# A change to a kernel

A Trainium2 kernel in raw Bass. Each change is traced through the code before it is run; then its result is given, and at the end why.

## The kernel

This version passes the check below. Parts that the changes do not touch are left out, as marked.

~~~python
from contextlib import ExitStack
import concourse.bass as bass
from concourse import mybir
FP32 = mybir.dt.float32
FP32R = mybir.dt.float32r
I32 = mybir.dt.int32
ALU = mybir.AluOpType
ACT = mybir.ActivationFunctionType
AX = mybir.AxisListType
P = 128
def flamingo_block(nc, x, ctx_kv, mask, g_xattn, g_ffn, w1, b1, w2, b2, router_w, router_b, e_w1, e_w2, out):
    B, S, D = x.shape
    KEYS = ctx_kv.shape[1]
    E, _, F2 = e_w1.shape
    F = F2 // 2
    DC = D // P
    NG = S // P
    N = B * S
    NT = N // P
    KB = B * KEYS
    EPS = 1e-5
    SCALE = float(D) ** -0.5
    ROW = D + 2
    MIN_TILES = 3
    PIECES = 3
    PW = F2
    EW = PIECES * PW
    MAXT = NT + MIN_TILES * (E - 1)
# ... lines 29 to 34 stand in the diff
    x_groups = x.rearrange("b (s p) d -> s p b d", p=P)
# ... lines 36 to 41 left out
    with ExitStack() as top:
        def buffers(stack, make):
            return lambda name, shape, dt=FP32: stack.enter_context(make(name, shape, dt))
        sb = buffers(top, nc.sbuf_tensor)
        def sem(name):
            return top.enter_context(nc.semaphore(name))
# ... lines 48 to 50 left out
        ident = sb("ident", [P, P])
        col_of_tile = sb("col_of_tile", [P, COLS])
        tanh_g = sb("tanh_g", [P, 2])
# ... lines 54 to 62 stand in the diff
        x_in = sb1("x_in", [P, XR, B, D])
        x_row = sb1("x_row", [P, 2, B, ROW])
        mask_in = sb1("mask_in", [P, NG, KEYS])
        mask_c = sb1("mask_c", [P, 2, B, KEYS])
        bias_c = sb1("bias_c", [P, KB])
        keys_t = sb1("keys_t", [P, DC, KB])
        values = sb1("values", [KEYS, B, D])
        router_c = sb1("router_c", [P, DC, E])
        router_b_all = sb1("router_b_all", [P, E])
# ... lines 72 to 85 stand in the diff
        prob_sum = sb1("prob_sum", [P, 2, B])
        prob_inv = sb1("prob_inv", [P, 2, B])
# ... lines 88 to 91 left out
        sb0 = buffers(prep, nc.sbuf_tensor)
# ... lines 93 to 102 stand in the diff
        bq_wide = sb0("bq_wide", [P, DC, P])
        router_in = sb0("router_in", [P, DC, E])
# ... lines 105 to 111 stand in the diff
        ones = sbr("ones", [P, P])
        ones_wide = sbr("ones_wide", [P, E * NT])
        slot_iota = sbr("slot_iota", [P, P])
        expert_m8 = sbr("expert_m8", [P, E])
        token_mN = sbr("token_mN", [P, NT])
# ... lines 117 to 120 left out
        first = sbr("first", [P, NT])
        gate = sbr("gate", [P, NT])
# ... lines 123 to 126 left out
        tiles_f = sbr("tiles_f", [P, E])
        bounds = sbr("bounds", [P, E + 1])
# ... lines 129 to 139 stand in the diff
        ps_p = ps1("ps_p", [P, 512])
        ps_o = ps1("ps_o", [P, 2, D])
        ps_l = ps1("ps_l", [P, 512])
# ... lines 143 to 160 left out
        py = ps2("py", [P, HALF])
# ... lines 162 to 164 left out
        misc_loaded = sem("misc_loaded")
        x_loaded = [sem(f"x_loaded{i}") for i in range(XR)]
        rows_stored = [sem(f"rows_stored{i}") for i in range(2)]
        piece_loaded = sem("piece_loaded")
        consts_ready = sem("consts_ready")
        tanh_ready = sem("tanh_ready")
        prep_pe = sem("prep_pe")
        prep_sb = sem("prep_sb")
        prep_dve = sem("prep_dve")
# ... lines 174 to 184 stand in the diff
        probs_ready = sem("probs_ready")
# ... lines 186 to 200 left out
        onehot_ready = sem("onehot_ready")
# ... lines 202 to 208 stand in the diff
        tables_ready = sem("tables_ready")
        w_hi_ready = sem("w_hi_ready")
        w_ready = sem("w_ready")
# ... lines 212 to 217 left out
        xlo_ready = sem("xlo_ready")
        up_psum = [sem(f"up_psum{j}") for j in range(2)]
        silu_ready = [sem(f"silu_ready{j}") for j in range(2)]
        hidden_ready = [sem(f"hidden_ready{j}") for j in range(2)]
        ht_psum = [sem(f"ht_psum{j}") for j in range(2)]
        hhi_ready = [sem(f"hhi_ready{j}") for j in range(2)]
        hlo_ready = [sem(f"hlo_ready{j}") for j in range(2)]
# ... lines 225 to 231 stand in the diff
        block = top.enter_context(nc.Block())
        @block.sync
        def _(sp):
            sp.dma_start(ctx_in[:], ctx_kv.rearrange("b k d -> k b d")).then_inc(proj_loaded, 16)
            sp.dma_start(w1_in[:], w1.rearrange("(c p) d -> p c d", p=P)).then_inc(proj_loaded, 16)
            sp.dma_start(w2_in[:], w2.rearrange("(c p) d -> p c d", p=P)).then_inc(proj_loaded, 16)
            with nc.allow_non_contiguous_dma(reason="small vectors"):
                sp.dma_start(b1_in[:], b1.rearrange("(c p) -> p c", p=P)).then_inc(proj_loaded, 16)
# ... lines 240 to 270 left out
        def _(pool):
            step = [0]
            def link(instruction):
                step[0] += 1
                instruction.then_inc(pool_step, 1)
                pool.wait_ge(pool_step, step[0])
            link(nc.gpsimd.memset(ident[:], 0.0))
            nc.gpsimd.affine_select(out=ident[:], in_=ident[:], compare_op=ALU.not_equal, fill=1.0, base=0,
# ... lines 279 to 302 stand in the diff
                                        in1=mask_in[:, g:g + 1, :].to_broadcast([P, B, KEYS]),
                                        op=ALU.add).then_inc(mask_c_ready, 1)
# ... lines 305 to 311 stand in the diff
            def low0(c):
# ... lines 313 to 316 left out
                if c % 2:
                    lo.then_inc(w_ready, 1)
# ... lines 319 to 334 left out
            nc.gpsimd.affine_select(out=before[:], in_=before[:], compare_op=ALU.is_gt, fill=0.0, base=0,
# ... lines 336 to 341 stand in the diff
                           channel_multiplier=1, allow_small_or_imprecise_dtypes=True)
            nc.gpsimd.iota(col_of_tile[:], [[1, COLS]], base=0, channel_multiplier=0,
# ... lines 344 to 361 stand in the diff
            def gather(t, now):
                nc.gpsimd.tensor_copy(idx_now[:, 0:1], idx_gather[:, bass.ds(t, 1)]).then_inc(idx_now_ready, 1)
                pool.wait_ge(idx_now_ready, now + 1)
                pool.indirect_dma_start(x_sorted[:], None, rows, bass.IndirectOffsetOnAxis(ap=idx_now[:, 0:1], axis=0),
                                        bounds_check=last_row(t), oob_is_err=False).then_inc(gathered, 16)
            def scatter(t, now):
                pool.wait_ge(out_ready, t + 2)
# ... lines 369 to 384 left out
        def _(act):
# ... lines 386 to 414 stand in the diff
                    act.wait_ge(attn_psum, 2 * g)
                nc.scalar.copy(probs_t[:], ps_p[0:KEYS, :]).then_inc(pt_ready, 1)
# ... lines 417 to 423 left out
            def softmax(g):
# ... lines 425 to 429 left out
                for b in range(B):
                    last = nc.scalar.activation(probs[:, r, b], masked[:, b], ACT.Exp, bias=neg_max[:, r, b:b + 1],
                                                accum_out=prob_sum[:, r, b:b + 1])
# ... lines 433 to 439 stand in the diff
                    copy_x1t(i - 3)
                if i - 1 < NG:
                    softmax(i - 1)
                if i - 1 < N_CHUNK:
# ... lines 444 to 451 stand in the diff
                nc.scalar.copy(xt_hi[:], px[:, 0:D].rearrange("p (k n) -> p k n", k=DC)).then_inc(xhi_ready, 1)
            def residual_copy(t):
                act.wait_ge(gathered, t * 16 + 16)
                act.wait_ge(gathered, t * 16 + 16)
                nc.scalar.copy(residual[:, bass.ds((t & (RES - 1)) * D, D)], x_sorted[:, 0:D]).then_inc(res_ready, 1)
            def gate_half(t, j, start):
                act.wait_ge(up_psum[j], t + 1)
                if not start:
                    act.wait_ge(hidden_ready[j], t)
                nc.scalar.activation(silu[:, j], pa[j][:], ACT.Silu).then_inc(silu_ready[j], 1)
# ... lines 462 to 468 stand in the diff
            def tile(t, start):
                gate_half(t, 0, start)
                residual_copy(t + 1)
                act.wait_ge(up_psum[1], t + 1)
# ... lines 473 to 484 stand in the diff
                h_high(t, 1, start)
            tile(0, True)
            with act.Fori(1, total) as t:
                tile(t, False)
# ... lines 489 to 516 stand in the diff
                for b in range(B):
                    last = nc.vector.bn_stats(bn1[:, r, b], x_in[:, g % XR, b])
# ... lines 519 to 525 stand in the diff
            def mask_and_max(g):
                r = g % 2
                dve.wait_ge(scores_psum, g + 1)
# ... lines 529 to 536 stand in the diff
                r = g % 2
# ... lines 538 to 563 left out
            def keep_logits(g):
                dve.wait_ge(logits_psum, g + 1)
# ... lines 566 to 571 stand in the diff
                if 0 <= i - 2 < NG:
# ... lines 573 to 582 left out
            def link(instruction):
                step[0] += 1
                instruction.then_inc(route_step, 1)
                dve.wait_ge(route_step, step[0])
# ... lines 587 to 627 left out
            link(nc.vector.tensor_copy(pos_i[:, 0], first[:]))
            nc.vector.tensor_scalar(pos_i[:, 1], pos_i[:, 0], 7, None, ALU.arith_shift_right)
# ... lines 630 to 665 stand in the diff
                if not (isinstance(t, int) and t == 0):
                    dve.wait_ge(xt_psum, t)
                nc.vector.tensor_scalar(x_norm[:], x_sorted[:, 0:D], x_sorted[:, D + 1:D + 2], x_sorted[:, D:D + 1],
                                        ALU.mult, ALU.subtract).then_inc(xnorm_ready, 1)
# ... lines 670 to 673 left out
            def multiply(t, j, start):
# ... lines 675 to 677 left out
                nc.vector.tensor_tensor(out=hidden[:, j], in0=pg[j][:], in1=silu[:, j], op=ALU.mult
                                        ).then_inc(hidden_ready[j], 1)
            def h_low(t, j):
                dve.wait_ge(hhi_ready[j], t + 1)
                nc.vector.tensor_tensor(out=ht_lo[:, j], in0=ph[j][:], in1=ht_hi[:, j].bitcast(FP32),
                                        op=ALU.subtract).then_inc(hlo_ready[j], 1)
# ... lines 684 to 690 stand in the diff
            def tile(t, start):
# ... lines 692 to 694 left out
                multiply(t, 1, start)
# ... lines 696 to 702 stand in the diff
                    dve.wait_ge(w_hi_ready, piece + (N_CHUNK - PIECES + 1))
                    nc.vector.tensor_tensor(out=w_lo[:, bass.ds(slot + src, PW)], in0=staging[:, bass.ds(src, PW)],
                                            in1=w_hi[:, bass.ds(slot + src, PW)].bitcast(FP32),
                                            op=ALU.subtract).then_inc(w_ready, 1)
                h_low(t, 1)
            dve.sem_inc(out_ready, 1)
# ... lines 709 to 716 left out
        def _(pe):
# ... lines 718 to 729 stand in the diff
                                               ident[0:KEYS, 0:KEYS])
            last.then_inc(prep_pe, 1)
# ... lines 732 to 776 stand in the diff
# ... lines 777 to 780 left out
            def transpose_x1(g):
# ... lines 782 to 784 left out
                for k in range(DC):
                    for b in range(B):
                        last = nc.tensor.transpose(ps_x[k][:, b * P:(b + 1) * P], x_row[:, g % 2, b, k * P:(k + 1) * P],
# ... lines 788 to 799 stand in the diff
# ... lines 800 to 806 left out
            def route_logits(g):
# ... lines 808 to 810 left out
                for b in range(B):
                    for k in range(DC):
# ... lines 813 to 823 stand in the diff
# ... lines 824 to 833 left out
            pe.wait_ge(consts_ready, 3)
# ... lines 835 to 861 stand in the diff
                        for w in ws:
                            for ps, col in ((pa[j], j * HALF), (pg[j], F + j * HALF)):
                                last = mm(ps[:], xt[:, k], w[:, bass.ds(slot + (k * PW + col), HALF)], start=n == 0,
                                          stop=n == 3 * DC - 1)
                            n += 1
                last.then_inc(up_psum[j], 1)
            def transpose_h(t, j, start=False):
                pe.wait_ge(hidden_ready[j], t + 1)
                if j == 0 and not start:
                    pe.wait_ge(hlo_ready[0], t)
                for c in range(HC):
# ... lines 873 to 881 stand in the diff
                        for w in ws:
                            last = mm(py[:, 0:D], ht[:, j, c * P:(c + 1) * P],
                                      w[:, bass.ds(slot + (DC * PW + (j * HC + c) * D), D)],
# ... lines 885 to 914 stand in the diff
# ... lines 915 to 928 left out
~~~

## The check

Each version is built for the chip and then run in the instruction-level simulator with its race detector on. The run must end, and the outputs must be finite and agree with the reference within bounds. A version can fail by a data race, a semaphore race, a deadlock, NaN or inf, wrong values, a read of memory that it has not written, or a refusal by the build. The simulator fills memory that was never written with NaN and refuses most reads of bytes that still belong to an earlier tile. The race detector takes semaphore waits and drains, with what follows from them, as order. Queue order serves between TensorE's matmuls and transposes, except in the row-tile case below; on another engine it does not order a compute instruction's write after an earlier compute instruction's read, whatever the distance. It also counts as data races, when nothing orders them, two engines on one PSUM bank and 32-partition quadrant, reads included; two matmuls from different row tiles of one tiling mode into one bank and quadrant; and two Pool instructions in which different Q7 cores both read or both write the same 16 partitions, the cores being counted from each operand's start partition. A wait on an engine's compute instruction covers its earlier compute instructions. Most reads of SBUF or PSUM bytes last written under another tensor's name are refused, padding included.

## Change 1, to the kernel above

~~~diff
--- before.py
+++ after.py
@@ -29,6 +29,7 @@
     COLS = MAXT + 1
     HALF = 512
     HC = HALF // P
+    HOT = 8
     RES = 4
     XR = 4
     assert DC == 2 and F == 2 * HALF and (F // P) * D == PW and D * F2 == DC * P * PW
@@ -54,9 +55,8 @@
         idx_gather = sb("idx_gather", [P, COLS], I32)
         idx_scatter = sb("idx_scatter", [P, COLS], I32)
         gate_sorted = sb("gate_sorted", [P, COLS])
-        last_sorted = sb("last_sorted", [1, 1], I32)
-        tile_expert = sb("tile_expert", [1, COLS], I32)
-        tile_piece = sb("tile_piece", [1, COLS], I32)
+        tables = sb("tables", [4, P], I32)
+        tile_expert, tile_first, tile_piece, last_sorted = (tables[r:r + 1, :] for r in range(4))
         part1 = ExitStack()
         sb1 = buffers(part1, nc.sbuf_tensor)
         ps1 = buffers(part1, nc.psum_tensor)
@@ -72,14 +72,12 @@
         bn1 = sb1("bn1", [P, 2, B, 6])
         mv1 = sb1("mv1", [P, 2, B, 2])
         rstd1 = sb1("rstd1", [P, 2, B])
-        mr1 = sb1("mr1", [P, 2, B])
         bn2 = sb1("bn2", [P, 2, B, 6])
         mv2 = sb1("mv2", [P, 2, B, 2])
         rstd2 = sb1("rstd2", [P, NG, B])
         var_eps = sb1("var_eps", [P, 2, 2, B])
         minus_half = sb1("minus_half", [P, B])
-        q = sb1("q", [P, B, D])
-        q_t = sb1("q_t", [P, DC, B * P])
+        x_t = sb1("x_t", [P, DC, B * P])
         masked = sb1("masked", [P, B, KEYS])
         neg_max = sb1("neg_max", [P, 2, B])
         probs = sb1("probs", [P, 2, B, KEYS])
@@ -93,10 +91,12 @@
         ctx_in = sb0("ctx_in", [KEYS, B, D])
         w1_in = sb0("w1_in", [P, DC, D])
         w2_in = sb0("w2_in", [P, DC, D])
-        w1_t = sb0("w1_t", [P, DC, D])
+        w1_mean = sb0("w1_mean", [P, 2, DC])
+        w1_c = sb0("w1_c", [P, DC, D])
         w2_t = sb0("w2_t", [P, DC, D])
         ctx_t = sb0("ctx_t", [P, DC, KB])
-        h_t = sb0("h_t", [P, DC, KB])
+        m_t = sb0("m_t", [P, DC, D])
+        m_c = sb0("m_c", [P, DC, D])
         b1_in = sb0("b1_in", [P, DC])
         b2_in = sb0("b2_in", [P, DC])
         bq = sb0("bq", [P, DC])
@@ -105,7 +105,6 @@
         mean_of = sb0("mean_of", [P, P])
         gates_in = sb0("gates_in", [P, 2])
         kp_t = sb0("kp_t", [P, DC, KB])
-        u_t = sb0("u_t", [P, DC, KB])
         prep.close()
         sbr = buffers(part1, nc.sbuf_tensor)
         before = sbr("before", [P, P])
@@ -129,11 +128,13 @@
         shift = sbr("shift", [P, E])
         pos_i = sbr("pos_i", [P, 3, NT], I32)
         pos_f = sbr("pos_f", [P, 2, NT])
-        slot_hot = sbr("slot_hot", [P, 8, P])
-        tile_hot = sbr("tile_hot", [P, 8, 2 * COLS])
-        tab_a = sbr("tab_a", [1, COLS, E])
-        tab_b = sbr("tab_b", [1, COLS, E])
-        tab_e = sbr("tab_e", [1, 4, COLS])
+        slot_hot = x_in[:].rearrange("p r b d -> p (r b d)").rearrange("p (t s) -> p t s", s=P)
+        tile_eq = sbr("tile_eq", [P, HOT, COLS])
+        tile_hot = sbr("tile_hot", [P, NT, 2, COLS])
+        part_iota = sbr("part_iota", [P, 1])
+        tab_w = sbr("tab_w", [P, 2, E])
+        tab_k = sbr("tab_k", [P, 3])
+        tab = sbr("tab", [P, 4])
         ps_q = [ps1(f"ps_q{k}", [P, B * P]) for k in range(DC)]
         ps_x = [ps1(f"ps_x{k}", [P, B * P]) for k in range(DC)]
         ps_s = ps1("ps_s", [P, 512])
@@ -174,11 +175,15 @@
         bn1_ready = sem("bn1_ready")
         mv1_ready = sem("mv1_ready")
         pool_step = sem("pool_step")
-        q_ready = sem("q_ready")
+        rstd1_ready = sem("rstd1_ready")
+        mt_ready = sem("mt_ready")
+        bias_ready = sem("bias_ready")
+        tab_ready = sem("tab_ready")
+        tab_psum = sem("tab_psum")
         rstd2_ready = sem("rstd2_ready")
         mask_c_ready = sem("mask_c_ready")
-        qt_psum = sem("qt_psum")
-        qt_ready = sem("qt_ready")
+        xt1_psum = sem("xt1_psum")
+        xt1_ready = sem("xt1_ready")
         scores_psum = sem("scores_psum")
         masked_ready = sem("masked_ready")
         max_ready = sem("max_ready")
@@ -202,7 +207,9 @@
         ranks_psum = sem("ranks_psum")
         pos_ready = sem("pos_ready")
         gate_ready = sem("gate_ready")
-        slot_hot_ready = sem("slot_hot_ready")
+        act_distance = sem("act_distance")
+        act_slot_hot = sem("act_slot_hot")
+        pool_slot_hot = sem("pool_slot_hot")
         tile_hot_ready = sem("tile_hot_ready")
         lists_step = sem("lists_step")
         lists_ready = sem("lists_ready")
@@ -225,7 +232,6 @@
         down_psum = [sem(f"down_psum{j}") for j in range(2)]
         out_ready = sem("out_ready")
         scattered = sem("scattered")
-        HOT = 4
         NB = NT // HOT
         W_CHUNK = PW // 2
         N_CHUNK = PIECES * PW // W_CHUNK
@@ -279,24 +285,18 @@
                                     pattern=[[-1, P]], channel_multiplier=1).then_inc(consts_ready, 1)
             nc.gpsimd.memset(mean_of[:], 1.0 / D)
             nc.gpsimd.memset(minus_half[:], -0.5).then_inc(consts_ready, 1)
-            def rstd_of(variance, tmp, result):
-                link(nc.gpsimd.tensor_scalar(tmp, variance, EPS, None, ALU.add))
-                link(nc.gpsimd.tensor_tensor(out=result, in0=tmp, in1=minus_half[:], op=ALU.pow))
             def norm1(g):
                 r = g % 2
                 pool.wait_ge(mv1_ready, g + 1)
-                rstd_of(mv1[:, r, :, 1], var_eps[:, 0, r], rstd1[:, r])
-                link(nc.gpsimd.tensor_tensor(out=mr1[:, r], in0=mv1[:, r, :, 0], in1=rstd1[:, r], op=ALU.mult))
-                if g:
-                    pool.wait_ge(qt_psum, g)
-                for b in range(B):
-                    last = nc.gpsimd.tensor_scalar(q[:, b], x_in[:, g % XR, b], rstd1[:, r, b:b + 1],
-                                                   mr1[:, r, b:b + 1], ALU.mult, ALU.subtract)
-                last.then_inc(q_ready, 1)
+                if g >= 2:
+                    pool.wait_ge(masked_ready, g - 1)
+                link(nc.gpsimd.tensor_scalar(var_eps[:, 0, r], mv1[:, r, :, 1], EPS, None, ALU.add))
+                nc.gpsimd.tensor_tensor(out=rstd1[:, r], in0=var_eps[:, 0, r], in1=minus_half[:],
+                                        op=ALU.pow).then_inc(rstd1_ready, 1)
             def mask1(g):
                 if g == 0:
                     pool.wait_ge(misc_loaded, 80)
-                    pool.wait_ge(prep_sb, 12)
+                    pool.wait_ge(bias_ready, 1)
                 if g >= 2:
                     pool.wait_ge(masked_ready, g - 1)
                 nc.gpsimd.tensor_tensor(out=mask_c[:, g % 2], in0=bias_c[:].rearrange("p (b k) -> p b k", b=B),
@@ -305,7 +305,8 @@
             def norm2(g):
                 r = g % 2
                 pool.wait_ge(mv2_ready, g + 1)
-                rstd_of(mv2[:, r, :, 1], var_eps[:, 1, r], rstd2[:, g])
+                link(nc.gpsimd.tensor_scalar(var_eps[:, 1, r], mv2[:, r, :, 1], EPS, None, ALU.add))
+                link(nc.gpsimd.tensor_tensor(out=rstd2[:, g], in0=var_eps[:, 1, r], in1=minus_half[:], op=ALU.pow))
                 nc.gpsimd.tensor_copy(x_row[:, r, :, D + 1], rstd2[:, g])
                 nc.gpsimd.tensor_tensor(out=x_row[:, r, :, D], in0=mv2[:, r, :, 0], in1=rstd2[:, g],
                                         op=ALU.mult).then_inc(rstd2_ready, 1)
@@ -336,6 +337,7 @@
                                     pattern=[[1, P]], channel_multiplier=-1)
             nc.gpsimd.memset(ones[:], 1.0)
             nc.gpsimd.memset(ones_wide[:], 1.0)
+            nc.gpsimd.iota(part_iota[:], [[0, 1]], base=0, channel_multiplier=1, allow_small_or_imprecise_dtypes=True)
             nc.gpsimd.iota(slot_iota[:], [[1, P]], base=0, channel_multiplier=0, allow_small_or_imprecise_dtypes=True)
             nc.gpsimd.iota(expert_m8[:], [[1, E]], base=-E, channel_multiplier=0, allow_small_or_imprecise_dtypes=True)
             nc.gpsimd.iota(token_mN[:].rearrange("p (g b) -> p g b", b=B), [[P, NG], [S, B]], base=-N,
@@ -344,18 +346,14 @@
                            allow_small_or_imprecise_dtypes=True).then_inc(consts_ready, 1)
             pool.wait_ge(pos_ready, 1)
             pool.wait_ge(consts_ready, 3)
-            for n in range(NB):
-                if n >= 2:
-                    pool.wait_ge(lists_step, n - 1)
-                for t in range(n * HOT, (n + 1) * HOT):
-                    last = nc.gpsimd.tensor_scalar(slot_hot[:, t % 8], slot_iota[:], pos_f[:, 1, t:t + 1], None,
-                                                   ALU.is_equal)
-                last.then_inc(slot_hot_ready, 1)
+            for t in range((NB - 1) * HOT, NT):
+                last = nc.gpsimd.tensor_scalar(slot_hot[:, t], slot_iota[:], pos_f[:, 1, t:t + 1], None, ALU.is_equal)
+            last.then_inc(pool_slot_hot, 1)
             pool.wait_ge(lists_ready, 2)
             pool.wait_ge(tables_ready, 1)
             for i in range(2):
                 pool.wait_ge(rows_stored[i], 16 * (NG // 2))
-            last_tile = pool.value_load(last_sorted[0:1, 0:1], min_val=E * MIN_TILES - 1, max_val=MAXT - 1)
+            last_tile = pool.value_load(last_sorted[:, 0:1], min_val=E * MIN_TILES - 1, max_val=MAXT - 1)
             total = pool.snap(last_tile + 1)
             def last_row(t):
                 return N - 1 if isinstance(t, int) else pool.snap((t >> 6) + (N - 1))
@@ -386,29 +384,28 @@
             act.wait_ge(misc_loaded, 80)
             nc.scalar.activation(tanh_g[:], gates_in[:], ACT.Tanh).then_inc(tanh_ready, 1)
             act.wait_ge(prep_pe, 1)
-            nc.scalar.copy(w1_t[:], ps_q[0][:].rearrange("p (c d) -> p c d", c=DC)).then_inc(prep_sb, 1)
-            act.wait_ge(prep_pe, 3)
+            nc.scalar.copy(w2_t[:], ps_q[0][:].rearrange("p (c d) -> p c d", c=DC)).then_inc(prep_sb, 1)
+            act.wait_ge(prep_pe, 2)
             nc.scalar.copy(ctx_t[:, 0], ps_x[0][:, 0:KB]).then_inc(prep_sb, 1)
-            act.wait_ge(prep_pe, 5)
-            nc.scalar.activation(h_t[:, 0], ps_s[:, 0:KB], ACT.Identity, bias=b1_in[:, 0:1]).then_inc(prep_sb, 1)
+            act.wait_ge(prep_pe, 4)
+            nc.scalar.copy(m_t[:], ps_p[:].rearrange("p (c d) -> p c d", c=DC)).then_inc(mt_ready, 1)
             act.wait_ge(prep_pe, 6)
-            nc.scalar.activation(kp_t[:, 0], ps_q[0][:, 0:KB], ACT.Identity, bias=b2_in[:, 0:1]).then_inc(prep_sb, 1)
+            act.wait_ge(prep_dve, 4)
+            nc.scalar.activation(kp_t[:, 0], ps_q[0][:, 0:KB], ACT.Identity, bias=bq[:, 0:1]).then_inc(prep_sb, 1)
             act.wait_ge(prep_pe, 8)
-            nc.scalar.copy(u_t[:, 0], ps_x[0][:, 0:KB]).then_inc(prep_sb, 1)
-            act.wait_ge(prep_pe, 9)
-            nc.scalar.mul(keys_t[:, 0], ps_s[:, 0:KB], SCALE).then_inc(prep_sb, 1)
+            nc.scalar.mul(keys_t[:, 0], ps_x[0][:, 0:KB], SCALE).then_inc(prep_sb, 1)
             def high0(c):
                 if c % 2 == 0:
                     act.wait_ge(piece_loaded, 16 * (c // 2 + 1))
                 at = slice(c * W_CHUNK, (c + 1) * W_CHUNK)
                 nc.scalar.copy(w_hi[:, at], staging[:, at]).then_inc(w_hi_ready, 1)
-            def copy_qt(g):
-                act.wait_ge(qt_psum, g + 1)
+            def copy_xt(g):
+                act.wait_ge(xt1_psum, g + 1)
                 if g:
                     act.wait_ge(scores_psum, g)
                 for k in range(DC):
-                    last = nc.scalar.copy(q_t[:, k], ps_q[k][:])
-                last.then_inc(qt_ready, 1)
+                    last = nc.scalar.copy(x_t[:, k], ps_q[k][:])
+                last.then_inc(xt1_ready, 1)
             def copy_pt(g):
                 act.wait_ge(pt_psum, g + 1)
                 if g:
@@ -433,7 +430,7 @@
                 last.then_inc(probs_ready, 1)
             for i in range(1, NG + 3):
                 if i - 1 < NG:
-                    copy_qt(i - 1)
+                    copy_xt(i - 1)
                 if 0 <= i - 2 < NG:
                     copy_pt(i - 2)
                 if 0 <= i - 3 < NG:
@@ -444,8 +441,19 @@
                     high0(i - 1)
             act.wait_ge(centered, 1)
             nc.scalar.activation(work_b[:], work_b[:], ACT.Exp).then_inc(gate_exp, 1)
+            act.wait_ge(pos_ready, 1)
+            act.wait_ge(consts_ready, 3)
+            for n in range(1, NB - 1):
+                for t in range(n * HOT, (n + 1) * HOT):
+                    last = nc.scalar.activation(slot_hot[:, t], slot_iota[:], ACT.Abs, bias=pos_f[:, 1, t:t + 1], scale=-1.0)
+                last.then_inc(act_distance, 1)
+                act.wait_ge(act_distance, n)
+                batch = slot_hot[:, n * HOT:(n + 1) * HOT]
+                nc.scalar.activation(batch, batch, ACT.Relu, bias=ones[:, 0:1], scale=-1.0).then_inc(act_slot_hot, 1)
+            act.wait_ge(tab_psum, 1)
+            nc.scalar.copy(tables[:], ps_l[0:4, 0:P]).then_inc(tables_ready, 1)
             act.wait_ge(tables_ready, 1)
-            last_tile = act.value_load(last_sorted[0:1, 0:1], min_val=E * MIN_TILES - 1, max_val=MAXT - 1)
+            last_tile = act.value_load(last_sorted[:, 0:1], min_val=E * MIN_TILES - 1, max_val=MAXT - 1)
             total = act.snap(last_tile + 1)
             def x_high(t):
                 act.wait_ge(xt_psum, t + 1)
@@ -462,7 +470,7 @@
             def h_high(t, j, start):
                 act.wait_ge(ht_psum[j], t + 1)
                 if not start:
-                    act.wait_ge(down_psum[j], t)
+                    act.wait_ge(down_psum[j], t + j)
                 nc.scalar.copy(ht_hi[:, j], ph[j][:]).then_inc(hhi_ready[j], 1)
             residual_copy(0)
             x_high(0)
@@ -473,12 +481,12 @@
                 x_high(t + 1)
                 gate_half(t, 1, start)
                 h_high(t, 0, start)
-                piece = act.value_load(tile_piece[0:1, bass.ds(t, 1)], min_val=0, max_val=E * PIECES - 1)
+                piece = act.value_load(tile_piece[:, bass.ds(t, 1)], min_val=0, max_val=E * PIECES - 1)
                 with act.If(piece > 0):
                     slot = ((piece // PIECES) & 1) * EW
                     src = (piece % PIECES) * PW
-                    if not start:
-                        act.wait_ge(down_psum[1], t)
+                    first = act.value_load(tile_first[:, bass.ds(t, 1)], min_val=0, max_val=MAXT)
+                    act.wait_ge(down_psum[1], first + 1)
                     act.wait_ge(piece_loaded, (piece + 1) * 16)
                     act.wait_ge(piece_loaded, (piece + 1) * 16)
                     nc.scalar.copy(w_hi[:, bass.ds(slot + src, PW)], staging[:, bass.ds(src, PW)]).then_inc(w_hi_ready, 1)
@@ -489,28 +497,33 @@
         @block.vector
         def _(dve):
             dve.wait_ge(proj_loaded, 80)
+            nc.vector.tensor_reduce(w1_mean[:, 0], w1_in[:], AX.X, ALU.add).then_inc(prep_dve, 1)
+            dve.wait_ge(prep_dve, 1)
+            nc.vector.tensor_scalar(w1_mean[:, 1], w1_mean[:, 0], 1.0 / D, None, ALU.mult).then_inc(prep_dve, 1)
+            dve.wait_ge(prep_dve, 2)
+            nc.vector.tensor_tensor(out=w1_c[:], in0=w1_in[:], in1=w1_mean[:, 1].unsqueeze(2).to_broadcast([P, DC, D]),
+                                    op=ALU.subtract).then_inc(prep_dve, 1)
             dve.wait_ge(prep_pe, 2)
-            nc.vector.tensor_copy(w2_t[:], ps_q[1][:].rearrange("p (c d) -> p c d", c=DC)).then_inc(prep_sb, 1)
-            dve.wait_ge(prep_pe, 3)
             nc.vector.tensor_copy(ctx_t[:, 1], ps_x[1][:, 0:KB]).then_inc(prep_sb, 1)
-            dve.wait_ge(prep_pe, 5)
-            nc.vector.tensor_scalar(h_t[:, 1], ps_p[:, 0:KB], b1_in[:, 1:2], None, ALU.add).then_inc(prep_sb, 1)
-            nc.vector.tensor_tensor(out=bq[:], in0=ps_l[:, 0:DC], in1=b2_in[:], op=ALU.add).then_inc(prep_dve, 1)
-            dve.wait_ge(prep_dve, 1)
-            nc.vector.tensor_copy(bq_wide[:], bq[:].unsqueeze(2).to_broadcast([P, DC, P])).then_inc(prep_dve, 1)
-            dve.wait_ge(prep_pe, 6)
-            nc.vector.tensor_scalar(kp_t[:, 1], ps_q[1][:, 0:KB], b2_in[:, 1:2], None, ALU.add).then_inc(prep_sb, 1)
-            dve.wait_ge(prep_pe, 8)
-            nc.vector.tensor_copy(u_t[:, 1], ps_x[1][:, 0:KB]).then_inc(prep_sb, 1)
-            dve.wait_ge(prep_pe, 9)
-            nc.vector.tensor_scalar(bias_c[:], ps_o[:].rearrange("p a d -> p (a d)")[:, 0:KB], SCALE, None, ALU.mult)
-            nc.vector.tensor_scalar(keys_t[:, 1], ps_p[:, 0:KB], SCALE, None, ALU.mult).then_inc(prep_sb, 1)
             dve.wait_ge(tanh_ready, 1)
             nc.vector.tensor_scalar(values[:], ctx_in[:], tanh_g[0:KEYS, 0:1], None, ALU.mult)
-            dve.wait_ge(misc_loaded, 80)
+            dve.wait_ge(prep_pe, 3)
             nc.vector.tensor_tensor(out=router_c[:], in0=router_in[:],
-                                    in1=ps_l[:, 64:64 + E].unsqueeze(1).to_broadcast([P, DC, E]),
-                                    op=ALU.subtract).then_inc(prep_dve, 1)
+                                    in1=ps_o[:, 1, 0:E].unsqueeze(1).to_broadcast([P, DC, E]), op=ALU.subtract)
+            dve.wait_ge(prep_pe, 4)
+            nc.vector.tensor_tensor(out=bq[:], in0=ps_l[:, 0:DC], in1=b2_in[:], op=ALU.add).then_inc(prep_dve, 1)
+            dve.wait_ge(prep_dve, 4)
+            nc.vector.tensor_copy(bq_wide[:], bq[:].unsqueeze(2).to_broadcast([P, DC, P])).then_inc(prep_dve, 1)
+            dve.wait_ge(prep_pe, 5)
+            nc.vector.tensor_copy(m_c[:], ps_s[:].rearrange("p (c d) -> p c d", c=DC)).then_inc(prep_sb, 1)
+            dve.wait_ge(prep_pe, 6)
+            nc.vector.tensor_scalar(kp_t[:, 1], ps_q[1][:, 0:KB], bq[:, 1:2], None, ALU.add).then_inc(prep_sb, 1)
+            def last_of_preparation():
+                dve.wait_ge(prep_pe, 7)
+                nc.vector.tensor_scalar(bias_c[:], ps_o[:].rearrange("p a d -> p (a d)")[:, 0:KB], SCALE, None,
+                                        ALU.mult).then_inc(bias_ready, 1)
+                dve.wait_ge(prep_pe, 8)
+                nc.vector.tensor_scalar(keys_t[:, 1], ps_x[1][:, 0:KB], SCALE, None, ALU.mult).then_inc(prep_sb, 1)
             def stats1(g):
                 r = g % 2
                 dve.wait_ge(x_loaded[g % XR], 16 * (g // XR + 1))
@@ -519,7 +532,7 @@
                 last.then_inc(bn1_ready, 1)
                 dve.wait_ge(bn1_ready, g + 1)
                 if g >= 2:
-                    dve.wait_ge(q_ready, g - 1)
+                    dve.wait_ge(rstd1_ready, g - 1)
                 for b in range(B):
                     last = nc.vector.bn_aggr(mv1[:, r, b], bn1[:, r, b])
                 last.then_inc(mv1_ready, 1)
@@ -529,8 +542,12 @@
                 dve.wait_ge(mask_c_ready, g + 1)
                 if g:
                     dve.wait_ge(probs_ready, g)
-                nc.vector.tensor_tensor(out=masked[:], in0=ps_s[:, 0:KB].rearrange("p (b k) -> p b k", b=B),
-                                        in1=mask_c[:, r], op=ALU.add).then_inc(masked_ready, 1)
+                dve.wait_ge(rstd1_ready, g + 1)
+                for b in range(B):
+                    last = nc.vector.scalar_tensor_tensor(out=masked[:, b], in0=ps_s[:, b * KEYS:(b + 1) * KEYS],
+                                                          scalar=rstd1[:, r, b:b + 1], in1=mask_c[:, r, b],
+                                                          op0=ALU.mult, op1=ALU.add)
+                last.then_inc(masked_ready, 1)
                 dve.wait_ge(masked_ready, g + 1)
                 nc.vector.tensor_reduce(neg_max[:, r], masked[:], AX.X, ALU.max, negate=True).then_inc(max_ready, 1)
             def invert_sums(g):
@@ -566,6 +583,7 @@
                 nc.vector.tensor_copy(logits[:, g * B:(g + 1) * B], ps_l[:, 0:B * E].rearrange("p (b e) -> p b e", b=B)
                                       ).then_inc(logits_ready, 1)
             stats1(0)
+            last_of_preparation()
             for i in range(1, NG + 3):
                 if i - 1 < NG:
                     mask_and_max(i - 1)
@@ -630,36 +648,40 @@
             link(nc.vector.tensor_scalar(pos_i[:, 2], pos_i[:, 0], P - 1, None, ALU.bitwise_and))
             nc.vector.tensor_copy(pos_f[:], pos_i[:, 1:3]).then_inc(pos_ready, 1)
             dve.wait_ge(pos_ready, 1)
+            link(nc.vector.tensor_scalar(tab_w[:, 0], bounds[:, 0:E], part_iota[:], None, ALU.is_le))
+            link(nc.vector.tensor_tensor(out=tab_w[:, 1], in0=tab_w[:, 0], in1=bounds[:, 0:E], op=ALU.mult))
+            nc.vector.tensor_reduce(tab_k[:, 0:1], tab_w[:, 0], AX.X, ALU.add)
+            link(nc.vector.tensor_reduce(tab[:, 1:2], tab_w[:, 1], AX.X, ALU.max))
+            link(nc.vector.tensor_tensor(out=tab_k[:, 1:2], in0=part_iota[:], in1=tab[:, 1:2], op=ALU.subtract))
+            link(nc.vector.scalar_tensor_tensor(out=tab_k[:, 2:3], in0=tab_k[:, 0:1], scalar=float(PIECES),
+                                                in1=tab_k[:, 1:2], op0=ALU.mult, op1=ALU.add))
+            link(nc.vector.scalar_tensor_tensor(out=tab_k[:, 2:3], in0=tab_k[:, 1:2], scalar=float(PIECES),
+                                                in1=tab_k[:, 2:3], op0=ALU.is_lt, op1=ALU.mult))
+            nc.vector.tensor_scalar(tab[:, 0:1], tab_k[:, 0:1], -1.0, None, ALU.add)
+            nc.vector.tensor_scalar(tab[:, 3:4], bounds[:, E:E + 1], -1.0, None, ALU.add)
+            nc.vector.scalar_tensor_tensor(out=tab[:, 2:3], in0=tab_k[:, 2:3], scalar=float(E * PIECES),
+                                           in1=tab_k[:, 2:3], op0=ALU.is_lt, op1=ALU.mult).then_inc(tab_ready, 1)
             for n in range(NB):
-                if n >= 2:
-                    dve.wait_ge(lists_step, n - 1)
-                for t in range(n * HOT, (n + 1) * HOT):
-                    nc.vector.tensor_scalar(tile_hot[:, t % 8, 0:COLS], col_of_tile[:], pos_f[:, 0, t:t + 1],
-                                            token_mN[:, t:t + 1], ALU.is_equal, ALU.mult)
-                    last = nc.vector.tensor_scalar(tile_hot[:, t % 8, COLS:2 * COLS], col_of_tile[:],
-                                                   pos_f[:, 0, t:t + 1], gate[:, t:t + 1], ALU.is_equal, ALU.mult)
+                batch = slice(n * HOT, (n + 1) * HOT)
+                if n == 0:
+                    nc.vector.tensor_tensor(out=slot_hot[:, batch], in0=slot_iota[:].unsqueeze(1).to_broadcast([P, HOT, P]),
+                                            in1=pos_f[:, 1, batch].unsqueeze(2).to_broadcast([P, HOT, P]), op=ALU.is_equal)
+                link(nc.vector.tensor_tensor(out=tile_eq[:], in0=col_of_tile[:].unsqueeze(1).to_broadcast([P, HOT, COLS]),
+                                             in1=pos_f[:, 0, batch].unsqueeze(2).to_broadcast([P, HOT, COLS]),
+                                             op=ALU.is_equal))
+                for v, value in enumerate((token_mN, gate)):
+                    last = nc.vector.tensor_tensor(out=tile_hot[:, batch, v], in0=tile_eq[:],
+                                                   in1=value[:, batch].unsqueeze(2).to_broadcast([P, HOT, COLS]),
+                                                   op=ALU.mult)
                 last.then_inc(tile_hot_ready, 1)
-            cols = col_of_tile[0:1, :].unsqueeze(2).to_broadcast([1, COLS, E])
-            first_tile = bounds[0:1, 0:E].unsqueeze(1).to_broadcast([1, COLS, E])
-            link(nc.vector.tensor_tensor(out=tab_a[:], in0=cols, in1=first_tile, op=ALU.is_ge))
-            link(nc.vector.tensor_tensor(out=tab_b[:], in0=tab_a[:], in1=first_tile, op=ALU.mult))
-            link(nc.vector.tensor_reduce(tab_e[:, 0], tab_a[:], AX.X, ALU.add))
-            link(nc.vector.tensor_reduce(tab_e[:, 1], tab_b[:], AX.X, ALU.max))
-            link(nc.vector.tensor_tensor(out=tab_e[:, 2], in0=col_of_tile[0:1, :], in1=tab_e[:, 1], op=ALU.subtract))
-            link(nc.vector.scalar_tensor_tensor(out=tab_e[:, 3], in0=tab_e[:, 0], scalar=float(PIECES), in1=tab_e[:, 2],
-                                                op0=ALU.mult, op1=ALU.add))
-            link(nc.vector.scalar_tensor_tensor(out=tab_e[:, 1], in0=tab_e[:, 2], scalar=float(PIECES), in1=tab_e[:, 3],
-                                                op0=ALU.is_lt, op1=ALU.mult))
-            nc.vector.tensor_scalar(tile_expert[:], tab_e[:, 0], -1.0, None, ALU.add)
-            nc.vector.tensor_scalar(last_sorted[:], bounds[0:1, E:E + 1], -1.0, None, ALU.add)
-            nc.vector.scalar_tensor_tensor(out=tile_piece[:], in0=tab_e[:, 1], scalar=float(E * PIECES), in1=tab_e[:, 1],
-                                           op0=ALU.is_lt, op1=ALU.mult).then_inc(tables_ready, 1)
-            dve.wait_ge(lists_step, NB)
+                dve.wait_ge(tile_hot_ready, n + 1)
+            dve.wait_ge(lists_step, 1)
             nc.vector.tensor_scalar(idx_gather[:], ps_s[:, 0:COLS], float(N), float(N - 1), ALU.add, ALU.min).then_inc(lists_ready, 1)
             nc.vector.tensor_scalar(idx_scatter[:], ps_s[:, 0:COLS], float(N), None, ALU.add)
             nc.vector.tensor_copy(gate_sorted[:], ps_s[:, COLS:2 * COLS]).then_inc(lists_ready, 1)
             dve.wait_ge(lists_ready, 2)
-            last_tile = dve.value_load(last_sorted[0:1, 0:1], min_val=E * MIN_TILES - 1, max_val=MAXT - 1)
+            dve.wait_ge(tables_ready, 1)
+            last_tile = dve.value_load(last_sorted[:, 0:1], min_val=E * MIN_TILES - 1, max_val=MAXT - 1)
             total = dve.snap(last_tile + 1)
             def norm(t):
                 dve.wait_ge(gathered, t * 16 + 16)
@@ -684,7 +706,7 @@
             def finish(t):
                 if not (isinstance(t, int) and t == 0):
                     dve.wait_ge(scattered, t * 16)
-                dve.wait_ge(down_psum[1], t + 1)
+                dve.wait_ge(down_psum[1], t + 2)
                 nc.vector.scalar_tensor_tensor(out=out_tile[:], in0=py[:, 0:D], scalar=gate_sorted[:, bass.ds(t, 1)],
                                                in1=residual[:, bass.ds((t & (RES - 1)) * D, D)], op0=ALU.mult,
                                                op1=ALU.add).then_inc(out_ready, 1)
@@ -696,7 +718,7 @@
                 h_low(t, 0)
                 if not start:
                     finish(t - 1)
-                piece = dve.value_load(tile_piece[0:1, bass.ds(t, 1)], min_val=0, max_val=E * PIECES - 1)
+                piece = dve.value_load(tile_piece[:, bass.ds(t, 1)], min_val=0, max_val=E * PIECES - 1)
                 with dve.If(piece > 0):
                     slot = ((piece // PIECES) & 1) * EW
                     src = (piece % PIECES) * PW
@@ -718,12 +740,11 @@
             mm = nc.tensor.matmul
             pe.wait_ge(proj_loaded, 80)
             pe.wait_ge(consts_ready, 1)
-            for ps, w in ((ps_q[0], w1_in), (ps_q[1], w2_in)):
-                for dc in range(DC):
-                    for oc in range(DC):
-                        last = nc.tensor.transpose(ps[:, dc * D + oc * P:dc * D + (oc + 1) * P],
-                                                   w[:, oc, dc * P:(dc + 1) * P], ident[:])
-                last.then_inc(prep_pe, 1)
+            for k in range(DC):
+                for oc in range(DC):
+                    last = nc.tensor.transpose(ps_q[0][:, k * D + oc * P:k * D + (oc + 1) * P],
+                                               w2_in[:, oc, k * P:(k + 1) * P], ident[:])
+            last.then_inc(prep_pe, 1)
             for dc in range(DC):
                 for b in range(B):
                     last = nc.tensor.transpose(ps_x[dc][:, b * KEYS:(b + 1) * KEYS], ctx_in[:, b, dc * P:(dc + 1) * P],
@@ -732,45 +753,48 @@
             pe.wait_ge(misc_loaded, 80)
             pe.wait_ge(consts_ready, 2)
             for k in range(DC):
-                last = mm(ps_l[:, 64:64 + E], mean_of[:], router_in[:, k], start=k == 0, stop=k == DC - 1)
+                last = mm(ps_o[:, 1, 0:E], mean_of[:], router_in[:, k], start=k == 0, stop=k == DC - 1)
             last.then_inc(prep_pe, 1)
-            pe.wait_ge(prep_sb, 4)
+            pe.wait_ge(prep_sb, 3)
             for oc in range(DC):
                 for k in range(DC):
                     mm(ps_l[:, oc:oc + 1], w2_t[:, k, oc * P:(oc + 1) * P], b1_in[:, k:k + 1], start=k == 0,
                        stop=k == DC - 1)
-            for oc, ps in enumerate((ps_s, ps_p)):
-                for k in range(DC):
-                    last = mm(ps[:, 0:KB], w1_t[:, k, oc * P:(oc + 1) * P], ctx_t[:, k], start=k == 0, stop=k == DC - 1)
+            for dc in range(DC):
+                for k in range(DC):
+                    last = mm(ps_p[:, dc * D:(dc + 1) * D], w1_in[:, k, dc * P:(dc + 1) * P], w2_t[:, k], start=k == 0,
+                              stop=k == DC - 1)
+            last.then_inc(prep_pe, 1)
+            pe.wait_ge(prep_dve, 3)
+            for oc in range(DC):
+                for k in range(DC):
+                    last = mm(ps_s[:, oc * D:(oc + 1) * D], w2_t[:, k, oc * P:(oc + 1) * P], w1_c[:, k], start=k == 0,
+                              stop=k == DC - 1)
+            last.then_inc(prep_pe, 1)
+            pe.wait_ge(mt_ready, 1)
+            for oc in range(DC):
+                for k in range(DC):
+                    last = mm(ps_q[oc][:, 0:KB], m_t[:, k, oc * P:(oc + 1) * P], ctx_t[:, k], start=k == 0, stop=k == DC - 1)
             last.then_inc(prep_pe, 1)
             pe.wait_ge(prep_sb, 6)
-            for oc in range(DC):
-                for k in range(DC):
-                    last = mm(ps_q[oc][:, 0:KB], w2_t[:, k, oc * P:(oc + 1) * P], h_t[:, k], start=k == 0, stop=k == DC - 1)
-            last.then_inc(prep_pe, 1)
-            pe.wait_ge(prep_sb, 8)
-            pe.wait_ge(prep_dve, 2)
+            pe.wait_ge(prep_dve, 5)
             for k in range(DC):
                 last = mm(ps_o[:].rearrange("p a d -> p (a d)")[:, 0:KB], bq_wide[:, k], kp_t[:, k], start=k == 0,
                           stop=k == DC - 1)
             last.then_inc(prep_pe, 1)
-            for oc in range(DC):
-                for k in range(DC):
-                    last = mm(ps_x[oc][:, 0:KB], w2_in[:, k, oc * P:(oc + 1) * P], kp_t[:, k], start=k == 0, stop=k == DC - 1)
+            for dc in range(DC):
+                for k in range(DC):
+                    last = mm(ps_x[dc][:, 0:KB], m_c[:, k, dc * P:(dc + 1) * P], kp_t[:, k], start=k == 0, stop=k == DC - 1)
             last.then_inc(prep_pe, 1)
-            pe.wait_ge(prep_sb, 10)
-            for oc, ps in enumerate((ps_s, ps_p)):
-                for k in range(DC):
-                    last = mm(ps[:, 0:KB], w1_in[:, k, oc * P:(oc + 1) * P], u_t[:, k], start=k == 0, stop=k == DC - 1)
-            last.then_inc(prep_pe, 1)
-            def transpose_q(g):
-                pe.wait_ge(q_ready, g + 1)
+            def transpose_tokens(g):
+                pe.wait_ge(x_loaded[g % XR], 16 * (g // XR + 1))
                 if g:
-                    pe.wait_ge(qt_ready, g)
+                    pe.wait_ge(xt1_ready, g)
                 for k in range(DC):
                     for b in range(B):
-                        last = nc.tensor.transpose(ps_q[k][:, b * P:(b + 1) * P], q[:, b, k * P:(k + 1) * P], ident[:])
-                last.then_inc(qt_psum, 1)
+                        last = nc.tensor.transpose(ps_q[k][:, b * P:(b + 1) * P], x_in[:, g % XR, b, k * P:(k + 1) * P],
+                                                   ident[:])
+                last.then_inc(xt1_psum, 1)
             def transpose_probs(g):
                 pe.wait_ge(probs_ready, g + 1)
                 if g:
@@ -788,12 +812,12 @@
                                                    ident[:])
                 last.then_inc(x1t_psum, 1)
             def scores(g):
-                pe.wait_ge(qt_ready, g + 1)
+                pe.wait_ge(xt1_ready, g + 1)
                 if g:
                     pe.wait_ge(masked_ready, g)
                 for b in range(B):
                     for k in range(DC):
-                        last = mm(ps_s[:, b * KEYS:(b + 1) * KEYS], q_t[:, k, b * P:(b + 1) * P],
+                        last = mm(ps_s[:, b * KEYS:(b + 1) * KEYS], x_t[:, k, b * P:(b + 1) * P],
                                   keys_t[:, k, b * KEYS:(b + 1) * KEYS], start=k == 0, stop=k == DC - 1)
                 last.then_inc(scores_psum, 1)
             def attend(g, half):
@@ -813,11 +837,10 @@
                         last = mm(ps_l[:, b * E:(b + 1) * E], x1_t[:, k, b * P:(b + 1) * P], router_c[:, k],
                                   start=k == 0, stop=k == DC - 1)
                 last.then_inc(logits_psum, 1)
-            pe.wait_ge(prep_sb, 12)
-            pe.wait_ge(prep_dve, 3)
+            pe.wait_ge(prep_sb, 8)
             for i in range(1, NG + 3):
                 if i - 1 < NG:
-                    transpose_q(i - 1)
+                    transpose_tokens(i - 1)
                 if 0 <= i - 2 < NG:
                     transpose_probs(i - 2)
                 if 0 <= i - 3 < NG:
@@ -835,27 +858,30 @@
             hot = onehot[:].rearrange("p e t -> p (e t)")
             mm(ps_q[0][:, 0:E * NT], before[:], hot, start=True, stop=True)
             mm(ps_q[1][:, 0:E * NT], ones[:], hot, start=True, stop=True).then_inc(ranks_psum, 1)
+            pe.wait_ge(tab_ready, 1)
+            nc.tensor.transpose(ps_l[0:4, 0:P], tab[:], ident[:]).then_inc(tab_psum, 1)
             for n in range(NB):
-                pe.wait_ge(slot_hot_ready, n + 1)
+                if 0 < n < NB - 1:
+                    pe.wait_ge(act_slot_hot, n)
+                elif n:
+                    pe.wait_ge(pool_slot_hot, 1)
                 pe.wait_ge(tile_hot_ready, n + 1)
                 for t in range(n * HOT, (n + 1) * HOT):
-                    last = mm(ps_s[:, 0:2 * COLS], slot_hot[:, t % 8], tile_hot[:, t % 8], start=t == 0, stop=t == NT - 1)
-                last.then_inc(lists_step, 1)
+                    last = mm(ps_s[:, 0:2 * COLS], slot_hot[:, t], tile_hot[:, t].rearrange("p v c -> p (v c)"),
+                              start=t == 0, stop=t == NT - 1)
+            last.then_inc(lists_step, 1)
             pe.wait_ge(lists_ready, 2)
-            last_tile = pe.value_load(last_sorted[0:1, 0:1], min_val=E * MIN_TILES - 1, max_val=MAXT - 1)
+            pe.wait_ge(tables_ready, 1)
+            last_tile = pe.value_load(last_sorted[:, 0:1], min_val=E * MIN_TILES - 1, max_val=MAXT - 1)
             total = pe.snap(last_tile + 1)
             def transpose_x(t):
                 pe.wait_ge(xnorm_ready, t + 1)
-                if not (isinstance(t, int) and t == 0):
-                    pe.wait_ge(xlo_ready, t)
                 for k in range(DC):
                     last = nc.tensor.transpose(px[:, k * P:(k + 1) * P], x_norm[:, k * P:(k + 1) * P], ident[:])
                 last.then_inc(xt_psum, 1)
             def up(t, j, slot):
                 if j == 0:
                     pe.wait_ge(xlo_ready, t + 1)
-                if not (isinstance(t, int) and t == 0):
-                    pe.wait_ge(hidden_ready[j], t)
                 n = 0
                 for k in range(DC):
                     for xt, ws in ((xt_hi, (w_hi, w_lo)), (xt_lo, (w_hi,))):
@@ -873,9 +899,6 @@
                     last = nc.tensor.transpose(ph[j][:, c * P:(c + 1) * P], hidden[:, j, c * P:(c + 1) * P], ident[:])
                 last.then_inc(ht_psum[j], 1)
             def down(t, j, slot):
-                pe.wait_ge(hlo_ready[j], t + 1)
-                if j == 0:
-                    pe.wait_ge(out_ready, t + 1)
                 n = 0
                 for c in range(HC):
                     for ht, ws in ((ht_hi, (w_hi, w_lo)), (ht_lo, (w_hi,))):
@@ -885,30 +908,42 @@
                                       start=j == 0 and n == 0, stop=j == 1 and n == 3 * HC - 1)
                             n += 1
                 last.then_inc(down_psum[j], 1)
+            pe.sem_inc(down_psum[1], 1)
             transpose_x(0)
             pe.wait_ge(w_ready, PIECES)
             up(0, 0, 0)
             up(0, 1, 0)
             transpose_x(1)
             transpose_h(0, 0, start=True)
+            expert_now = pe.alloc_register("expert_now")
+            expert_old = pe.alloc_register("expert_old")
+            pe.reg_mov(expert_now, 0)
+            pe.reg_mov(expert_old, 0)
             with pe.Fori(1, total) as t:
-                expert = pe.value_load(tile_expert[0:1, bass.ds(t, 1)], min_val=0, max_val=E - 1)
-                slot = pe.snap((expert & 1) * EW)
-                old = pe.value_load(tile_expert[0:1, bass.ds(t - 1, 1)], min_val=0, max_val=E - 1)
-                old_slot = pe.snap((old & 1) * EW)
-                pe.wait_ge(w_ready, expert * PIECES + PIECES)
-                up(t, 0, slot)
+                now = pe.snap(expert_now)
+                old = pe.snap(expert_old)
+                pe.wait_ge(w_ready, now * PIECES + DC)
+                up(t, 0, (now & 1) * EW)
                 transpose_h(t - 1, 1)
-                up(t, 1, slot)
+                up(t, 1, (now & 1) * EW)
+                following = pe.value_load(tile_expert[:, bass.ds(t + 1, 1)], min_val=0, max_val=E - 1)
                 transpose_x(t + 1)
                 transpose_h(t, 0)
-                down(t - 1, 0, old_slot)
-                down(t - 1, 1, old_slot)
-            old = pe.value_load(tile_expert[0:1, bass.ds(last_tile, 1)], min_val=0, max_val=E - 1)
-            old_slot = pe.snap((old & 1) * EW)
+                pe.wait_ge(out_ready, t)
+                pe.wait_ge(w_ready, old * PIECES + PIECES)
+                down(t - 1, 0, (old & 1) * EW)
+                pe.wait_ge(hlo_ready[1], t)
+                down(t - 1, 1, (old & 1) * EW)
+                pe.reg_mov(expert_old, now)
+                pe.reg_mov(expert_now, following)
+            old = pe.snap(expert_old)
             transpose_h(last_tile, 1)
-            down(last_tile, 0, old_slot)
-            down(last_tile, 1, old_slot)
+            pe.wait_ge(hlo_ready[0], last_tile + 1)
+            pe.wait_ge(out_ready, last_tile + 1)
+            pe.wait_ge(w_ready, old * PIECES + PIECES)
+            down(last_tile, 0, (old & 1) * EW)
+            pe.wait_ge(hlo_ready[1], last_tile + 1)
+            down(last_tile, 1, (old & 1) * EW)
 _INS = ['x', 'ctx_1024', 'fside_1xSxS2_0', 'g_xattn', 'g_ffn', 'L0_xattn_W1', 'L0_xattn_b1', 'L0_xattn_W2',
         'L0_xattn_b2', 'L0_ffn_router_w', 'L0_ffn_router_b', 'L0_ffn_w1', 'L0_ffn_w2']
 def kernel(**inputs):
~~~

### Trace

1. Hunks in order.
- `HOT` moves up and becomes 8.
- `tables` [4, P] I32 replaces three tensors; `tile_expert`, `tile_first`, `tile_piece`, `last_sorted` become partitions 0, 1, 2, 3.
- `mr1`, `q` go; `q_t` becomes `x_t`.
- Prep buffers: `w1_mean`, `w1_c`, `m_t`, `m_c` come; `w1_t`, `h_t`, `u_t` go.
- `slot_hot` becomes a view of `x_in`; `tile_eq`, `tile_hot`, `part_iota`, `tab_w`, `tab_k`, `tab` are new.
- New semaphores: `rstd1_ready`, `mt_ready`, `bias_ready`, `tab_ready`, `tab_psum`, `xt1_psum`, `xt1_ready`, `act_distance`, `act_slot_hot`, `pool_slot_hot`.
- Pool: `norm1` makes only `rstd1`; `mask1` waits on `bias_ready`; last one-hot batch only.
- ACT: new prep order, `copy_xt`, middle one-hot batches, copy of `tables`, new `down_psum` counts.
- DVE: new prep, `rstd1` applied to scores, per-partition tables, `finish` waits `t + 2`.
- PE: new prep, `transpose_tokens` from `x_in`, table transpose, waits moved, expert registers.

2. `prep_pe` now counts: 1 w2 transpose (`ps_q[0]`), 2 ctx transposes (`ps_x`), 3 router mean (`ps_o[:, 1]`), 4 `bq` and `ps_p`, 5 `ps_s`, 6 `ps_q`, 7 `ps_o` bias, 8 `ps_x` keys. `prep_sb` has two writers. ACT increments after `w2_t`, `ctx_t[:, 0]`, `kp_t[:, 0]`, `keys_t[:, 0]`; DVE after `ctx_t[:, 1]`, `m_c`, `kp_t[:, 1]`, `keys_t[:, 1]`. PE waits for 3, 6, 8.

3. Can different increments meet those waits? `pe.wait_ge(prep_sb, 3)`: ACT's third needs `prep_pe` 6, DVE's second needs 5, and both follow the wait. Only the first three can count. Wait 6: the fourth increments of both engines need `prep_pe` 8, issued after it. Wait 8 takes all eight. Each wait is met by one set.

4. Prep PSUM banks. `ps_q[0]` is rewritten at step 6 after wait 3, which covers ACT's read. `ps_o[:, 1, 0:E]` is read by DVE for `router_c`, then overwritten at step 7 behind `prep_sb` 6, which contains DVE's later `kp_t[:, 1]` increment and so covers the read. `ps_s` is read for `m_c` before `scores(0)`, which sits behind `prep_sb` 8. ACT takes `ps_x[0]`, `ps_q[0]`, `ps_p`; DVE takes `ps_x[1]`, `ps_q[1]`, `ps_l`, `ps_s`, `ps_o`. No bank is shared. `router_in` and `b2_in` lose `dve.wait_ge(misc_loaded, 80)`, but `prep_pe` 3 follows `pe.wait_ge(misc_loaded, 80)`. `bias_c` reads `ps_o` before DVE's `keys_t` increment, so wait 8 orders later `attend` writes.

5. Prep values. With A = W1ᵀW2ᵀ in `m_t` and `bq` = W2·b1 + b2, `kp_t` = (W2W1)·ctx + `bq`. `m_c` = W2·(W1 minus its row mean over d), so `keys_t` sums to zero over d. Then x·keys equals (x − mean)·keys, and `rstd1` applied in `mask_and_max` completes the normalisation. `w1_mean` steps are chained by `prep_dve` 1, 2, 3; `bq` by 4; `bq_wide` by 5. The algebra agrees.

6. Attention loop. `rstd1[:, r]` is now read by DVE. For g = 2, Pool waits `masked_ready` ≥ 1, the increment of `mask_and_max(0)`, the last reader of slot 0. `mv1` rewrite waits `rstd1_ready` ≥ g − 1. `var_eps[:, 0, r]` is rewritten two groups later behind `mv1_ready` g + 1, which follows that wait. PE now reads `x_in` directly; the reload wait on the sync queue is left out.

7. `slot_hot` aliasing. It keeps the name `x_in`, so the name check is met. The view has XR·B·D/P = 8B slices with D = 256; NT = B·NG, so NG ≤ 8 is needed, and the shapes are left out. All writers wait `pos_ready`, which follows the logits of every group. Does ACT's batch give a one-hot? Abs(pos − iota), then Relu(1 − d) is 1 only at d = 0. `act.wait_ge(act_distance, n)` orders the in-place Relu after batch n; `ones` is behind `consts_ready` 3. DVE writes batch 0, covered by `tile_hot_ready` 1. `tile_eq` is rewritten only after `dve.wait_ge(tile_hot_ready, n + 1)`.

8. `tab` chain on DVE. The unlinked `tab_k[:, 0:1]` reduce is covered by the next link. `tab[:, 0:1]` and `tab[:, 3:4]` are covered by `tab_ready`. The fp32 transpose of [128, 4] goes to `ps_l[0:4, 0:P]`, after `tab_ready` and so after DVE's last `keep_logits`. ACT alone reads it, starting at partition 0, and writes all 4 × 128 words. Every engine waits `tables_ready` before loading.

9. Is a `value_load` from partitions 1, 2, 3 allowed? The old code read partition 0 only. The access pattern selects the partition through dim 0, as the Trainium skill, "SBUF — State Buffer", requires of operands. For a register load at partition 3, or at partition 2 with `bass.ds(t, 1)`, the Trainium skill does not say. This stays a risk of build refusal or of an offset resolved wrongly.

10. Range of `following`: it reads column t + 1 up to `total`. At p = `total`, `tab_w[:, 0]` compares only `bounds[:, 0:E]`, so the count is E and the value E − 1, inside `max_val`.

11. `down_psum[1]` starts at 1 through `pe.sem_inc`, so after `down(u, 1)` it holds u + 2. `h_high(t, 1)` waits t + 1, meaning `down(t − 1, 1)`; `h_high(t, 0)` still waits t. `finish(t)` waits t + 2. The weight copy waits `first + 1`, meaning `down(first − 1, 1)`, the last tile of expert e − 1, whose slot expert e + 1 takes. For e = 0 the seed meets it. Each count names one increment.

12. Removed PE waits. `transpose_x(t + 1)` lost `xlo_ready` ≥ t + 1, but `up(t, 0)` waited exactly that. `up(t, 0)` lost `hidden_ready[0]` ≥ t, waited by `transpose_h(t − 1, 0)` earlier. `up(t, 1)` follows `transpose_h(t − 1, 1)`, which waits `hidden_ready[1]` ≥ t. `down(t − 1, 0)` needs `hlo_ready[0]` ≥ t, waited in `transpose_h(t, 0)`; `out_ready` ≥ t and `hlo_ready[1]` ≥ t are restated. The tail restates all three with `last_tile + 1`.

13. `w_ready`: `up` reads pieces 0 and 1 (`k * PW`), so `now * 3 + 2` suffices; `down` reads piece 2 behind `old * 3 + 3`. Piece 3e + 3 + k is made at tile first + k. Expert e + 1 starts at first + 3 or later, since `MIN_TILES` is 3, and piece k = 2 needs only `up_psum[1]`, `ht_psum[0]` of tile first + 2 and `down(first − 1, 1)`, all issued earlier. No cycle forms.

14. Registers: at t = 1 both are 0, right because expert 0 owns tiles 0 to 2. `reg_mov(expert_old, now)` precedes the rewrite of `expert_now`, so `old` gets the value of tile t either way. Both are snapped afresh at the loop top and once after it.

15. No traced wait count, bank or value shows a fault. The open risks include the register loads from partitions 1 to 3, the unseen reload wait for `x_in`, the size of the `slot_hot` view, and the loop-carried registers. The riskiest access is ACT's `w_hi` overwrite, closed by `act.wait_ge(down_psum[1], first + 1)`. The version is expected to pass.

Verdict before the run: it passes the check (chance of passing: 57 in 100).

### Result

The version passed the check.

## Why change 1 passed

A near version failed with a data race:

~~~text
PsumBankConflict: PSUM bank conflict (core 0): DVE READ(ps_l) and the earlier PE WRITE(ps_l) both use PSUM bank 7, partitions 0-31, and nothing orders them: the earlier instruction is PE instruction #18 and engine DVE is only synchronized with PE instructions through #14.
Prior Instruction I-1515 :  PE Matmult out=[dt.float32@ps_l_set+1:[[512, 128], [1, 1]]] in=[dt.float32@b1_in_set+1:[[2, 128], [1, 1]], dt.float32@w2_t_set+384:[[512, 128], [1, 128]]] start_tensor_calc=False stop_tensor_calc=True tile_size=(128, 128) tile_position=(0, 0) 
[cut]
~~~

From that version to this one:

~~~diff
--- before.py
+++ after.py
@@ -510,5 +510,5 @@
             dve.wait_ge(prep_pe, 3)
             nc.vector.tensor_tensor(out=router_c[:], in0=router_in[:],
-                                    in1=ps_l[:, 64:64 + E].unsqueeze(1).to_broadcast([P, DC, E]), op=ALU.subtract)
+                                    in1=ps_o[:, 1, 0:E].unsqueeze(1).to_broadcast([P, DC, E]), op=ALU.subtract)
             dve.wait_ge(prep_pe, 4)
             nc.vector.tensor_tensor(out=bq[:], in0=ps_l[:, 0:DC], in1=b2_in[:], op=ALU.add).then_inc(prep_dve, 1)
@@ -754,5 +754,5 @@
             pe.wait_ge(consts_ready, 2)
             for k in range(DC):
-                last = mm(ps_l[:, 64:64 + E], mean_of[:], router_in[:, k], start=k == 0, stop=k == DC - 1)
+                last = mm(ps_o[:, 1, 0:E], mean_of[:], router_in[:, k], start=k == 0, stop=k == DC - 1)
             last.then_inc(prep_pe, 1)
             pe.wait_ge(prep_sb, 3)
~~~

The tight place is the router mean in PSUM. In the near version it went to `ps_l[:, 64:64 + E]`, and DVE read it after `dve.wait_ge(prep_pe, 3)` alone. In the new order PE goes on, behind `pe.wait_ge(prep_sb, 3)`, to the `bq` matmuls into `ps_l[:, oc:oc + 1]`. That wait counts `w2_t` and both `ctx_t` copies; DVE's increment precedes its `router_c` read, so nothing orders the pair.

The message names the PE side: out `ps_l_set+1`, inputs `b1_in_set+1` and `w2_t_set+384`, the last `bq` matmul (oc = 1, k = 1: 256 + 128). PE instructions number 4 + 2B + 2 through `prep_pe` 3, then four `bq` matmuls; with B = 4 (`ps_q[0]` has B·P columns and is viewed as DC × D = 512) that gives #14 and #18. The DVE instruction is cut; the `router_c` read is the one DVE read of `ps_l` that waits for `prep_pe` 3 and no more.

The rule is from the Trainium skill, "PSUM — Partial Sum Buffer": two engines on one bank and quadrant collide even at disjoint columns. The message agrees with it.

This version writes `mm(ps_o[:, 1, 0:E], ...)`. The next PE write to `ps_o` sits behind `pe.wait_ge(prep_sb, 6)`, which contains DVE's later `m_c` and `kp_t[:, 1]` increments. DVE's `ps_l` read waits `prep_pe` 4. Before the change the mean was also in `ps_l`, but DVE read it after `dve.wait_ge(prep_pe, 9)`, past both `ps_l` writes.

The trace in hindsight. No step that the verdict rests on is false, but four carry slips. Step 1 calls `tile_hot` new; it existed and was reshaped. Step 4 says `b2_in` loses `dve.wait_ge(misc_loaded, 80)`; in the old code its reads stood before that wait, so of the two only `router_in` lost it. Step 13 says that piece k = 2 "needs only" three events; ACT's `h_high(t, 0, start)` before the copy also waits `down_psum[0]` ≥ t, and DVE's `finish(t - 1)` before the `w_lo` write waits for `down(t - 1, 1)`. PE issues both at tile first + 2, before the `w_ready` wait of tile first + 3, so no cycle forms. Step 14 says both registers are snapped after the loop; only `expert_old` is. Step 4 decided it: it placed the `router_c` read in `ps_o` and closed the later write with `prep_sb` 6, whose set step 3 had fixed. It did not name the `bq` matmuls into `ps_l` as the neighbour of that read. Step 6 left the `x_in` reload wait open, step 7 the shapes. Step 13 rested partly on left-out lines: the calls of `low0` behind the first `w_ready` counts, and the piece loads. The pass settles, for the build and simulator only, the `value_load` from partitions 1 to 3, the `x_in` reload, the `slot_hot` view size and the loop-carried registers. On a chip these are not run.

To carry over. When a change reorders preparation matmuls, take each PSUM read and list the PE writes into the same bank issued after the increment it waits on, at any columns. Each that shares the read's 32-partition quadrant must be ordered after that read or, at other columns, before it, as `dve.wait_ge(prep_pe, 9)` did before the change, or go to a different bank or quadrant.
